# A change to a kernel

A Trainium2 kernel in raw Bass. Each change is traced through the code before it is run; then its result is given, and at the end why.

## The inputs

The reference program's inputs, by name, type and shape:

~~~text
dense_ctx: float32 [2048, 16]
ids: int32 [2048, 16]
tbl_0: float32 [1000, 256]
tbl_1: float32 [1000, 256]
tbl_2: float32 [1250, 256]
tbl_3: float32 [12500, 256]
tbl_4: float32 [1000, 256]
tbl_5: float32 [1250, 256]
tbl_6: float32 [1250, 256]
tbl_7: float32 [1000, 256]
tbl_8: float32 [1000, 256]
tbl_9: float32 [12500, 256]
tbl_10: float32 [1000, 256]
tbl_11: float32 [1000, 256]
tbl_12: float32 [12500, 256]
tbl_13: float32 [12500, 256]
tbl_14: float32 [12500, 256]
tbl_15: float32 [1000, 256]
W_top1: float32 [64, 512]
b_top1: float32 [512]
W_top2: float32 [512, 256]
b_top2: float32 [256]
W_top3: float32 [256, 1]
L0_rec_Ws: float32 [3, 16, 256]
L0_rec_bs: float32 [3, 16]
~~~

## The kernel

This version passes the check below. Lines that stand in the diff are not repeated here, as marked.

~~~python
# ... lines 1 to 7 stand in the diff
NB = B // P
NC = E // P
FB = 4
NK = F // FB
COLS = F * P
BANK = FB * P
PIECE = FB * BANK
ROWS = 2 * O
FF = F * F
LAST = NB - 1
STEPS = NB + 1
PAIRS = [(f, g, c) for f, g in ((0, 1), (0, 2), (1, 2), (0, 3), (1, 3), (2, 3)) for c in range(NC)]
NP = len(PAIRS)
# ... lines 21 to 33 stand in the diff
    return NK * NC * t + NC * block_order(t).index(k) + c + 1
def pair(t, f, g, c):
# ... lines 36 to 60 stand in the diff
    ctx = ExitStack()
    with ctx:
        def sb(name, shape, dt=f32):
            return ctx.enter_context(nc.sbuf_tensor(name, shape, dt))
        def sem(name):
            return ctx.enter_context(nc.semaphore(name))
        gathered = sb("gathered", [P, 2, F, E])
        xt = sb("xt", [P, 2, NC, COLS])
        squares = sb("squares", [P, NC, COLS])
        prods = sb("prods", [P, RING, PIECE])
        inner = sb("inner", [P, NC, NK, 2, 3 * P])
        relus = sb("relus", [P, RELUS, BANK])
        u_all = sb("u_all", [P, BANK])
# ... lines 74 to 91 stand in the diff
        bt2 = sb("bt2", [P, 2])
        h1 = sb("h1", [P, 4, WIDE])
# ... lines 94 to 100 stand in the diff
        top_loaded = sem("top_loaded")
        rows_loaded = [[sem(f"rows_loaded{r}{k}") for k in range(NK)] for r in range(2)]
        bias_ready = sem("bias_ready")
        sum_cleared = sem("sum_cleared")
        block_done = sem("block_done")
        xt_ready = sem("xt_ready")
        pair_ready = sem("pair_ready")
        pair_done = sem("pair_done")
        first_inner_ready = sem("first_inner_ready")
        inner_ready = sem("inner_ready")
        inner_done = sem("inner_done")
        squares_ready = sem("squares_ready")
        squares_done = sem("squares_done")
        clip_ready = sem("clip_ready")
        added = sem("added")
        zs_ready = sem("zs_ready")
        u_done = sem("u_done")
        u_ready = sem("u_ready")
        u_here = [sem(f"u_here{r}") for r in range(2)]
        u_next = [sem(f"u_next{r}") for r in range(2)]
# ... lines 121 to 127 stand in the diff
        top_done = sem("top_done")
# ... lines 129 to 141 stand in the diff
            return ap.rearrange("p (f b) -> p f b", f=FB).unsqueeze(2).to_broadcast([P, FB, FB, P])
        def over_f(ap):
            return ap.rearrange("p (g b) -> p g b", g=FB).unsqueeze(1).to_broadcast([P, FB, FB, P])
        def piece(ap):
            return ap.rearrange("p (f g b) -> p f g b", f=FB, g=FB)
        def inner_product(engine, t, d, k0):
            x = xt[:, t % 2, :, :].rearrange("p c (k n) -> p c k n", k=NK)[:, :, k0:, :]
            n = P * (FB - d)
            into = inner[:, :, k0:, min(d, 2) - 1, :]
            into = into[:, :, :, 2 * P:3 * P] if d == 3 else into[:, :, :, 0:n]
            return engine.tensor_tensor(into, x[:, :, :, 0:n], x[:, :, :, P * d:P * d + n], ALU.mult)
        @block.gpsimd
        def _(pool):
            pool.wait_ge(idx_loaded, 16)
            def gather(t):
                for k in block_order(t):
                    if t >= 2:
                        pool.wait_ge(block_done, turn(t - 2, k, NC - 1))
                    for f in range(FB * k, FB * (k + 1)):
                        pool.indirect_dma_start(
                            out=gathered[:, t % 2, f, :], out_offset=None, in_=tables[f],
                            in_offset=bass.IndirectOffsetOnAxis(ap=idx[:, F * t + f:F * t + f + 1].bitcast(u32),
                                                                axis=0),
                        ).then_inc(rows_loaded[t % 2][k], 16)
            def inner_products(t):
                pool.wait_ge(xt_ready, NK * NC * (t + 1))
                pool.wait_ge(inner_done, t)
                for d in range(1, FB):
                    inner_product(nc.gpsimd, t, d, 0).then_inc(inner_ready, 1)
            for t in range(3):
                gather(t)
            for t in range(1, NB):
                inner_products(t)
                if t + 2 < NB:
                    gather(t + 2)
        @block.sync
        def _(sp):
# ... lines 179 to 199 stand in the diff
                sp.dma_start(out[first:first + tiles, :].rearrange("a p -> (a p)").unsqueeze(0),
# ... lines 201 to 218 stand in the diff
        def _(dve):
            nc.vector.memset(ps_sum[:, 0:P], 0.0).then_inc(sum_cleared, 1)
            nc.vector.memset(ztop[:, LAST, :], 0.0).then_inc(cleared, 1)
            nc.vector.memset(u_sb[:, 0, :], 0.0).then_inc(cleared, 1)
            dve.wait_ge(consts_loaded, 16 * NCONST)
            nc.vector.tensor_tensor(bias0x2[:], bias0_sb[:], bias0_sb[:], ALU.add).then_inc(bias_ready, 1)
            def product(t, n):
                f, g, c = PAIRS[n]
                dve.wait_ge(xt_ready, max(turn(t, f, c), turn(t, g, c)))
                if NP * t + n >= RING:
                    dve.wait_ge(pair_done, NP * t + n - RING + 1)
                nc.vector.tensor_tensor(piece(prods[:, (NP * t + n) % RING, :]), over_f(x_bank(g, c)[:, :]),
                                        over_g(columns(t, f, c)), ALU.mult).then_inc(pair_ready, 1)
# ... lines 232 to 260 stand in the diff
            act.wait_ge(bias_ready, 1)
            def evacuate(t, k, c):
                act.wait_ge(block_done, turn(t, k, c))
                if t >= 2 and k == 0 and c == 0:
                    act.wait_ge(pair_ready, NP * (t - 1))
                    act.wait_ge(inner_ready, (FB - 1) * (t - 2))
                if t >= 1 and k == 0 and c == 0:
                    act.wait_ge(u_done, t)
                nc.scalar.activation(columns(t, k, c), x_bank(k, c)[:, :], ACT.Copy).then_inc(xt_ready, 1)
            def square(t):
                if t:
                    act.wait_ge(squares_done, t)
                for c in range(NC):
                    nc.scalar.activation(squares[:, c, :], xt[:, t % 2, c, :], ACT.Square).then_inc(squares_ready, 1)
            def clip(t, group):
                n = clipped(t, group) - 1
                if group == "squares":
                    act.wait_ge(squares_done, t + 1)
                elif group == "inner":
                    act.wait_ge(inner_done, t + 1)
                else:
                    act.wait_ge(pair_done, NP * t + 4 * ("ABC".index(group) + 1))
                if n >= RELUS:
                    act.wait_ge(added, n - RELUS + 1)
                width = {"squares": 2 * P, "inner": 3 * P}.get(group, BANK)
                bank = ps_misc if group in ("squares", "inner") else ps_pairs
                once = group == "squares"
                nc.scalar.activation(relus[:, n % RELUS, 0:width], bank[:, 0:width], ACT.Relu,
                                     bias=(bias0_sb if once else bias0x2)[:, 0:1],
                                     scale=1.0 if once else 2.0).then_inc(clip_ready, 1)
            def keep_sums(s):
# ... lines 292 to 312 stand in the diff
                if j < 4:
                    done = nc.scalar.activation(h1[:, j, 0:width], bank[:, 0:width], ACT.Relu, bias=bt1[:, j:j + 1])
                elif j < 6:
                    done = nc.scalar.activation(h2[:, j - 4, 0:width], bank[:, 0:width], ACT.Relu,
                                                bias=bt2[:, j - 4:j - 3])
                else:
                    if n:
                        act.wait_ge(stored, 16 * n)
                    done = nc.scalar.activation(y[0:1, 0:width], bank[0:1, 0:width], ACT.Copy)
                done.then_inc(top_ready, 1)
# ... lines 323 to 378 stand in the diff
        @block.tensor
        def _(pe):
            pe.wait_ge(ident_loaded, 16)
            def transposes(t, k, c):
                r = t % 2
                pe.wait_ge(rows_loaded[r][k], 16 * FB * (t // 2 + 1))
                if k == 2:
                    pe.wait_ge(xt_ready, turn(t, 0, c))
                elif k == 3:
                    pe.wait_ge(pair_ready, pair(t, 0, 1, c))
                elif t:
                    pe.wait_ge(pair_ready, pair(t - 1, k + 1, k + 2, c))
                for i in range(FB):
                    last = nc.tensor.transpose(x_bank(k, c)[:, P * i:P * (i + 1)],
                                               gathered[:, r, FB * k + i, P * c:P * (c + 1)], ident[:])
                last.then_inc(block_done, 1)
            def misc_free(t, what):
                if what == "u":
                    if t:
                        pe.wait_ge(clip_ready, clipped(t - 1, "inner"))
                elif what == "squares":
                    pe.wait_ge(u_ready, t + 1)
                else:
                    pe.wait_ge(clip_ready, clipped(t, "squares"))
            def contract(t, n):
                part, group = n // 2 % 2, n // 4
                c = n % NC
                pe.wait_ge(pair_ready, NP * t + n + 1)
                if n % 4 == 0 and (t or group):
                    pe.wait_ge(clip_ready, clipped(t, "ABC"[group - 1]) if group else clipped(t - 1, "C"))
                for q in range(FB):
                    last = nc.tensor.matmul(ps_pairs[ROWS * q:ROWS * (q + 1), :], w0_sb[:, part, c, :],
                                            prods[:, (NP * t + n) % RING, BANK * q:BANK * (q + 1)],
                                            start=(part == c == 0), stop=(part == 1 and c == NC - 1))
                last.then_inc(pair_done, 1)
            def contract_squares(t):
                misc_free(t, "squares")
                for c in range(NC):
                    pe.wait_ge(squares_ready, NC * t + c + 1)
                    for part in range(2):
                        for q in range(FB):
                            f = FB * q + 2 * part
                            last = nc.tensor.matmul(ps_misc[ROWS * q:ROWS * (q + 1), 0:2 * P], w0_sb[:, part, c, :],
                                                    squares[:, c, P * f:P * (f + 2)],
                                                    start=(part == c == 0), stop=(part == 1 and c == NC - 1))
                last.then_inc(squares_done, 1)
            def contract_inner(t):
                misc_free(t, "inner")
                if top_jobs(t):
                    n, j, _ = top_jobs(t)[-1]
                    pe.wait_ge(top_ready, NJOBS * n + j + 1)
                if t:
                    pe.wait_ge(inner_ready, (FB - 1) * t)
                else:
                    pe.wait_ge(first_inner_ready, FB - 1)
                for part in range(2):
                    for c in range(NC):
                        for q in range(FB):
                            last = nc.tensor.matmul(ps_misc[ROWS * q:ROWS * (q + 1), 0:3 * P], w0_sb[:, part, c, :],
                                                    inner[:, c, q, part, :],
                                                    start=(part == c == 0), stop=(part == 1 and c == NC - 1))
                last.then_inc(inner_done, 1)
            def add_sums(t, group):
# ... lines 442 to 482 stand in the diff
                for c in range(NC):
                    for j in range(NK):
                        last = nc.tensor.matmul(ps_misc[ROWS * j:ROWS * (j + 1), :], wu_sb[:, c, :],
                                                columns(s, j, c), start=(c == 0), stop=(c == NC - 1))
                last.then_inc(u_done, 1)
            def top(n, j, part=None):
# ... lines 489 to 512 stand in the diff
                into = bank[:, 0:width] if j < 6 else bank[0:ROWS, 0:width]
                for c in range(count) if part is None else [part]:
                    pe.wait_ge(top_ready, NJOBS * n + (c + 1 if j < 6 else 5 + c))
                    m = weights[:, c, P * (j - 4):P * (j - 3)] if j < 6 else weights[:, c, :]
                    done = nc.tensor.matmul(into, m, h[:, c, 0:width], start=(c == 0), stop=(c == count - 1))
                    if c == count - 1:
                        done.then_inc(top_done, 1)
            def top_slot(t, slot):
                jobs = top_jobs(t)
                if len(jobs) == 4:
                    top(*jobs[slot][:2])
                elif jobs:
                    n, j, count = jobs[0]
                    if slot < count:
                        top(n, j, slot)
            for k in range(3):
                for c in range(NC):
# ... lines 530 to 605 stand in the diff
    import numpy as np
    import concourse.bacc as bacc
    from concourse import mybir as mb
    from concourse.bass_utils import run_bass_kernel_spmd
    f4 = np.float32
    get = lambda n: np.asarray(inputs[n])
    Ws, bs = get("L0_rec_Ws"), get("L0_rec_bs")
    wt = Ws.reshape(L, O, NC, P).transpose(3, 2, 0, 1)
    o = np.arange(O)
    w0 = np.zeros((P, 2, NC, ROWS), f4)
    w0[:, 0, :, :O] = w0[:, 1, :, O:] = wt[:, :, 0]
# ... lines 617 to 634 stand in the diff
        "ids": np.ascontiguousarray(get("ids").reshape(NB, P, F).transpose(1, 0, 2)).reshape(P, NB * F),
        "dense": np.ascontiguousarray(get("dense_ctx").T).reshape(DENSE, NB, P),
# ... lines 637 to 648 stand in the diff
        "b_top2": np.ascontiguousarray(get("b_top2").reshape(2, P).T),
    }
    nc = bacc.Bacc("TRN2", target_bir_lowering=False, num_devices=1)
    aps = [nc.dram_tensor(f"in_{n}", a.shape, mb.dt.from_np(a.dtype), kind="ExternalInput").ap()
           for n, a in arrays.items()]
    out = nc.dram_tensor("out_y", (NB, P), mb.dt.float32, kind="ExternalOutput").ap()
    tower(nc, aps[:F], *aps[F:], out)
    r = run_bass_kernel_spmd(nc, [{f"in_{n}": a for n, a in arrays.items()}], core_ids=[0])
    return np.asarray(r.results[0]["out_y"]).reshape(B, 1)
~~~

## The check

Each version is built for the chip and then run in the instruction-level simulator with its race detector on. The run must end, and the outputs must be finite and agree with the reference within bounds. A version can fail by a data race, a semaphore race, a deadlock, NaN or inf, wrong values, a read of memory that it has not written, or a refusal by the build. The simulator fills memory that was never written with NaN and refuses most reads of bytes that still belong to an earlier tile.

## Change 1, to the kernel above

~~~diff
--- before.py
+++ after.py
@@ -1,7 +1,6 @@
 import concourse.bass as bass
 from concourse import mybir
 from contextlib import ExitStack
-from itertools import chain
 B, F, E, L, O = 2048, 16, 256, 3, 16
 DENSE, H1, H2 = 16, 512, 256
 P = 128
@@ -21,13 +20,16 @@
 RING = 4
 ZRING = 2
 NZ = NK
+LAYER_AFTER = (4, 5, 7, 8)
 GROUPS = ["A", "squares", "B", "inner", "C"]
 NG = len(GROUPS)
 RELUS = 2
-CHUNKS = [(0, 4), (4, 4), (8, 4), (12, 2), (14, 1), (15, 1)]
+LAST_STEP = NB
+CHUNKS = [(0, 4), (4, 4), (8, 4), (12, 2), (14, 2)]
 NCHUNK = len(CHUNKS)
 NJOBS = 7
 WIDE = 4 * P
+TOP_ROWS = L * O + DENSE
 def block_order(t):
     return (0, 1, 2, 3) if t == 0 else (0, 2, 1, 3)
 def turn(t, k, c):
@@ -36,25 +38,22 @@
     return NP * t + PAIRS.index((f, g, c)) + 1
 def clipped(t, group):
     return NG * t + GROUPS.index(group) + 1
+def layer_pieces(s):
+    return NZ // 2 if s == LAST_STEP else NZ
 def top_jobs(t):
     size = [1] * 4 + [4] * 2 + [2]
     jobs = []
     for n, (first, tiles) in enumerate(CHUNKS):
         start = first + tiles + 2
         if tiles == 4:
-            jobs += [(n, j, size[j]) for j in range(NJOBS) if t == min(NB, start + max(0, j - 3))]
-        elif t == start and t < STEPS + 1:
-            jobs += [(n, j, size[j]) for j in range(NJOBS)]
+            jobs += [(n, j, size[j]) for j in range(NJOBS) if t == start + max(0, j - 3)]
     return jobs
 def moves(s):
-    z0 = [(0, O, s)] if s < NB else []
-    z1 = [(ROWS * q + O, O, s - 1) for q in range(1, FB)] if 1 <= s <= NB else []
-    z2 = [(ROWS * q, O, s - 2) for q in range(1, FB)] if 2 <= s <= NB else []
-    return z0 + z1 + z2
+    return [(layer, s - layer) for layer in range(L) if 0 <= s - layer < NB]
 def moved(s):
     return 16 * sum(len(moves(i)) for i in range(s + 1))
-def tower(nc, tables, ids, dense, w0, wu, bias0, bias12, identity, pick0, pick12, select, w_top1, w_top2, w_top3,
-          b_top1, b_top2, out):
+def tower(nc, tables, ids, dense, w0, wu, bias0, bias12, identity, pick0, pick12, join, w_top1, w_z2, w_top2,
+          w_top3, b_top1, b_top2, out):
     f32, i32, u32 = mybir.dt.float32, mybir.dt.int32, mybir.dt.uint32
     ALU = mybir.AluOpType
     ACT = mybir.ActivationFunctionType
@@ -74,18 +73,21 @@
         u_sb = sb("u_sb", [P, 2, BANK])
         zprods = sb("zprods", [P, ZRING, PIECE])
         zs = sb("zs", [P, 2, P])
-        ztop = sb("ztop", [P, NB, P])
+        zc = sb("zc", [TOP_ROWS, 2, P])
+        zb = sb("zb", [P, F * P])
+        ztop = sb("ztop", [TOP_ROWS, NB, P])
         idx = sb("idx", [P, NB * F], i32)
         w0_sb = sb("w0_sb", [P, 2, NC, ROWS])
         wu_sb = sb("wu_sb", [P, NC, ROWS])
         bias0_sb = sb("bias0_sb", [P, 1])
         bias0x2 = sb("bias0x2", [P, 1])
-        bias12_sb = sb("bias12_sb", [P, 1])
+        bias12_sb = sb("bias12_sb", [P, 2])
         ident = sb("ident", [P, P])
         pick0_sb = sb("pick0_sb", [P, ROWS])
-        pick12_sb = sb("pick12_sb", [P, ROWS])
-        select_sb = sb("select_sb", [P, F, P])
-        wt1 = sb("wt1", [P, 2, H1])
+        pick12_sb = sb("pick12_sb", [P, 2, ROWS])
+        join_sb = sb("join_sb", [P, TOP_ROWS])
+        wt1 = sb("wt1", [TOP_ROWS, H1])
+        wz2 = sb("wz2", [P, H1])
         wt2 = sb("wt2", [P, 4, H2])
         wt3 = sb("wt3", [P, 2, ROWS])
         bt1 = sb("bt1", [P, 4])
@@ -94,7 +96,8 @@
         h2 = sb("h2", [P, 2, WIDE])
         y = sb("y", [1, WIDE])
         ps = [ctx.enter_context(nc.psum_tensor(f"ps{i}", [P, BANK], f32)) for i in range(8)]
-        ps_x, ps_pairs, ps_misc, ps_z, ps_sum = ps[0:4], ps[4], ps[5], ps[6], ps[7]
+        ps_x, ps_pairs, ps_misc, ps_u, ps_sum = ps[0:4], ps[4], ps[5], ps[6], ps[7]
+        z_dram = [nc.dram_tensor(f"z_dram{r}", (ROWS, P), f32).ap() for r in range(2)]
         idx_loaded = sem("idx_loaded")
         ident_loaded = sem("ident_loaded")
         consts_loaded = sem("consts_loaded")
@@ -121,7 +124,11 @@
         cleared = sem("cleared")
         dense_loaded = sem("dense_loaded")
         z_moved = sem("z_moved")
-        z_done = sem("z_done")
+        z_joined = sem("z_joined")
+        zc_ready = sem("zc_ready")
+        z_written = sem("z_written")
+        zb_here = sem("zb_here")
+        step_u_ready = sem("step_u_ready")
         zprods_ready = sem("zprods_ready")
         zclip_ready = sem("zclip_ready")
         zadded = sem("zadded")
@@ -129,13 +136,13 @@
         top_ready = sem("top_ready")
         stored = sem("stored")
         block = ctx.enter_context(nc.Block())
-        NCONST, NTOP = 7, 5
+        NCONST, NTOP = 7, 6
         def x_bank(k, c):
             return ps_x[c if k % 2 == 0 else NC + c]
-        def z_bank(s, i):
-            return ps_z if i == 0 or s < NB - 1 else ps_x[i - 1]
         def top_bank(n, j):
-            return (ps_misc, ps_pairs, *ps_x, ps_z)[j] if n == NCHUNK - 1 else ps_misc
+            if n < NCHUNK - 2:
+                return ps_misc
+            return (ps_misc, ps_pairs, *ps_x, ps_pairs)[j]
         def columns(t, k, c):
             return xt[:, t % 2, c, BANK * k:BANK * (k + 1)]
         def over_g(ap):
@@ -179,21 +186,36 @@
             sp.dma_start(idx[:], ids).then_inc(idx_loaded, 16)
             sp.dma_start(ident[:], identity).then_inc(ident_loaded, 16)
             for dst, src in ((w0_sb[:], w0), (wu_sb[:], wu), (bias0_sb[:], bias0), (bias12_sb[:], bias12),
-                             (pick0_sb[:], pick0), (pick12_sb[:], pick12), (select_sb[:], select)):
+                             (pick0_sb[:], pick0), (pick12_sb[:], pick12), (join_sb[:], join)):
                 sp.dma_start(dst, src).then_inc(consts_loaded, 16)
             sp.wait_ge(cleared, 2)
-            sp.dma_start(ztop[O:ROWS, :, :], dense).then_inc(dense_loaded, 16)
-            for dst, src in ((wt1[:], w_top1), (wt2[:], w_top2), (wt3[:], w_top3), (bt1[:], b_top1),
+            sp.dma_start(ztop[L * O:TOP_ROWS, :, :], dense).then_inc(dense_loaded, 16)
+            for dst, src in ((wt1[:], w_top1), (wz2[:], w_z2), (wt2[:], w_top2), (wt3[:], w_top3), (bt1[:], b_top1),
                              (bt2[:], b_top2)):
                 sp.dma_start(dst, src).then_inc(top_loaded, 16)
-            def move_u(s, layer, into, landed):
+            def move_u(s, layer, half, into, landed):
                 for j in range(NK):
-                    rows = slice(ROWS * j + O * layer, ROWS * j + O * (layer + 1))
-                    sp.dma_start(u_sb[rows, into % 2, :], u_all[rows, :]).then_inc(landed, 16)
+                    rows, to = ROWS * j + O * layer, ROWS * j + O * half
+                    sp.dma_start(u_sb[to:to + O, into % 2, :], u_all[rows:rows + O, :]).then_inc(landed, 16)
+            def repeat_z(s):
+                sp.wait_ge(zc_ready, s + 1)
+                sp.dma_start(z_dram[s % 2], zc[0:ROWS, s % 2, :]).then_inc(z_written, 16)
+                sp.wait_ge(z_written, 16 * (s + 1))
+                if s:
+                    sp.wait_ge(zprods_ready, NZ * s)
+                for half in range(2):
+                    if s == LAST_STEP:
+                        z = z_dram[s % 2][O + O // 2 * half:O + O // 2 * (half + 1), :]
+                    else:
+                        z = z_dram[s % 2][O * half:O * (half + 1), :]
+                    z = z.rearrange("g b -> (g b)")
+                    for j in range(NK):
+                        to = ROWS * j + O * half
+                        sp.dma_start(zb[to:to + O, 0:z.shape[0]], z.partition_broadcast(O)).then_inc(zb_here, 16)
             def move_z(s):
-                sp.wait_ge(zs_ready, s + 1)
-                for row, rows, t in moves(s):
-                    sp.dma_start(ztop[row:row + rows, t, :], zs[row:row + rows, s % 2, :]).then_inc(z_moved, 16)
+                for layer, t in moves(s):
+                    rows = slice(O * layer, O * (layer + 1))
+                    sp.dma_start(ztop[rows, t, :], zc[rows, s % 2, :]).then_inc(z_moved, 16)
             def store(n):
                 first, tiles = CHUNKS[n]
                 sp.wait_ge(top_ready, NJOBS * (n + 1))
@@ -201,18 +223,22 @@
                              y[:, 0:P * tiles]).then_inc(stored, 16)
             for t in range(NB + 2):
                 if t:
+                    repeat_z(t - 1)
                     move_z(t - 1)
                 if t < NB:
                     sp.wait_ge(u_ready, t + 1)
                     if t >= 2:
-                        sp.wait_ge(zprods_ready, NZ * (t - 1))
-                    move_u(t, 0, t, u_here[t % 2])
+                        sp.wait_ge(step_u_ready, t - 1)
+                    move_u(t, 0, 0, t, u_here[t % 2])
                     if t:
-                        sp.wait_ge(zprods_ready, NZ * t)
-                    move_u(t, 1, t + 1, u_next[(t + 1) % 2])
+                        sp.wait_ge(step_u_ready, t)
+                    move_u(t, 1, 1, t + 1, u_next[(t + 1) % 2])
+                    if t == LAST:
+                        move_u(t, 1, 0, LAST_STEP, u_here[LAST_STEP % 2])
                 for n, j, _ in top_jobs(t):
                     if j == NJOBS - 1:
                         store(n)
+            store(NCHUNK - 2)
             store(NCHUNK - 1)
             sp.wait_ge(stored, 16 * NCHUNK)
         @block.vector
@@ -232,29 +258,23 @@
             def layer_product(s, i):
                 n = NZ * s + i
                 if i == 0:
-                    if s < NB:
-                        dve.wait_ge(u_here[s % 2], 16 * NK * (s // 2 + 1))
-                    if s:
-                        dve.wait_ge(u_next[s % 2], 16 * NK * ((s + 1) // 2))
-                dve.wait_ge(z_done, n + 1)
+                    dve.wait_ge(zb_here, 16 * 2 * NK * (s + 1))
+                    dve.wait_ge(step_u_ready, s + 1)
                 if n >= ZRING:
                     dve.wait_ge(zadded, n - ZRING + 1)
-                nc.vector.tensor_tensor(piece(zprods[:, n % ZRING, :]), over_f(z_bank(s, i)[:, :]),
-                                        over_g(u_sb[:, s % 2, :]), ALU.mult).then_inc(zprods_ready, 1)
+                nc.vector.tensor_tensor(piece(zprods[:, n % ZRING, :]), over_f(zb[:, BANK * i:BANK * (i + 1)]),
+                                        over_g(ps_u[:, :]), ALU.mult).then_inc(zprods_ready, 1)
             for t in range(NB):
-                for i in range(NZ):
-                    product(t, 2 * i)
-                    product(t, 2 * i + 1)
-                    if t:
-                        layer_product(t - 1, i)
-                if t == 0:
-                    dve.wait_ge(xt_ready, NK * NC)
-                    for d in range(1, FB):
-                        inner_product(nc.vector, 0, d, 0).then_inc(first_inner_ready, 1)
-                for n in range(2 * NZ, NP):
+                for n in range(NP):
+                    if t == 0 and n == 8:
+                        dve.wait_ge(xt_ready, NK * NC)
+                        for d in range(1, FB):
+                            inner_product(nc.vector, 0, d, 0).then_inc(first_inner_ready, 1)
                     product(t, n)
+                    if t and n in LAYER_AFTER:
+                        layer_product(t - 1, LAYER_AFTER.index(n))
             for s in (NB - 1, NB):
-                for i in range(NZ):
+                for i in range(layer_pieces(s)):
                     layer_product(s, i)
         @block.scalar
         def _(act):
@@ -292,21 +312,32 @@
                 act.wait_ge(sum_cleared, 1)
                 act.wait_ge(added, NG * min(s + 1, NB))
                 if s:
-                    act.wait_ge(zadded, NZ * s)
+                    act.wait_ge(zadded, NZ * (s - 1) + layer_pieces(s - 1))
+                nc.scalar.activation(zs[:, s % 2, :], ps_sum[:, 0:P], ACT.Copy).then_inc(zs_ready, 1)
+            def keep_z(s):
+                act.wait_ge(z_joined, s + 1)
                 if s >= 2:
+                    act.wait_ge(z_written, 16 * s)
                     act.wait_ge(z_moved, moved(s - 1))
-                nc.scalar.activation(zs[:, s % 2, :], ps_sum[:, 0:P], ACT.Copy).then_inc(zs_ready, 1)
+                nc.scalar.activation(zc[:, s % 2, :], ps_sum[0:TOP_ROWS, P:2 * P], ACT.Copy).then_inc(zc_ready, 1)
             def keep_u(s):
                 act.wait_ge(u_done, s + 1)
                 if s:
                     act.wait_ge(u_here[(s - 1) % 2], 16 * NK * ((s - 1) // 2 + 1))
                     act.wait_ge(u_next[s % 2], 16 * NK * ((s + 1) // 2))
                 nc.scalar.activation(u_all[:, :], ps_misc[:, :], ACT.Copy).then_inc(u_ready, 1)
+            def step_u(s):
+                act.wait_ge(u_here[s % 2], 16 * NK * (s // 2 + 1))
+                if s:
+                    act.wait_ge(u_next[s % 2], 16 * NK * ((s + 1) // 2))
+                    act.wait_ge(zprods_ready, NZ * s)
+                nc.scalar.activation(ps_u[:, :], u_sb[:, s % 2, :], ACT.Copy).then_inc(step_u_ready, 1)
             def layer_clip(s, i):
                 n = NZ * s + i
                 act.wait_ge(zprods_ready, n + 1)
                 z = zprods[:, n % ZRING, :]
-                nc.scalar.activation(z, z, ACT.Relu, bias=bias12_sb[:, 0:1]).then_inc(zclip_ready, 1)
+                bias = bias12_sb[:, 1:2] if s == LAST_STEP else bias12_sb[:, 0:1]
+                nc.scalar.activation(z, z, ACT.Relu, bias=bias).then_inc(zclip_ready, 1)
             def top(n, j):
                 act.wait_ge(top_done, NJOBS * n + j + 1)
                 bank, width = top_bank(n, j), P * CHUNKS[n][1]
@@ -323,56 +354,73 @@
             for k in range(3):
                 for c in range(NC):
                     evacuate(0, k, c)
-            for t in range(NB + 2):
-                steady, steps = t < NB, t >= 1
-                if 1 <= t <= NB:
+            def top_slot(t, slot):
+                jobs = top_jobs(t)
+                if len(jobs) == 4:
+                    top(*jobs[slot][:2])
+                elif jobs and slot == jobs[0][2] - 1:
+                    top(*jobs[0][:2])
+            for t in range(NB):
+                steps = t >= 1
+                if steps:
                     clip(t - 1, "C")
-                if 1 <= t < NB:
                     evacuate(t, 1, 1)
-                if steps:
                     keep_sums(t - 1)
-                if t >= NB:
-                    layer_clip(t - 1, 0)
-                    layer_clip(t - 1, 1)
-                    for n, j, _ in top_jobs(t):
-                        top(n, j)
-                    layer_clip(t - 1, 2)
-                    layer_clip(t - 1, 3)
-                    continue
                 evacuate(t, 3, 0)
+                if steps:
+                    keep_z(t - 1)
                 evacuate(t, 3, 1)
-                if steps:
-                    layer_clip(t - 1, 0)
-                keep_u(t)
                 square(t)
                 clip(t, "A")
+                keep_u(t)
+                if t == 0:
+                    step_u(0)
+                if steps:
+                    layer_clip(t - 1, 0)
+                if t + 1 < NB:
+                    evacuate(t + 1, 0, 0)
+                clip(t, "squares")
+                if top_jobs(t):
+                    act.wait_ge(top_loaded, 16 * NTOP)
+                top_slot(t, 0)
+                if t + 1 < NB:
+                    evacuate(t + 1, 0, 1)
                 if steps:
                     layer_clip(t - 1, 1)
-                clip(t, "squares")
-                jobs = top_jobs(t)
-                first_layer = len(jobs) == 4
-                if jobs:
-                    act.wait_ge(top_loaded, 16 * NTOP)
-                if first_layer:
-                    top(*jobs[0][:2])
-                    top(*jobs[1][:2])
+                top_slot(t, 1)
                 if t + 1 < NB:
-                    for k in (0, 2):
-                        for c in range(NC):
-                            evacuate(t + 1, k, c)
+                    evacuate(t + 1, 2, 0)
+                    evacuate(t + 1, 2, 1)
+                top_slot(t, 2)
+                clip(t, "B")
+                top_slot(t, 3)
                 if steps:
                     layer_clip(t - 1, 2)
-                if first_layer:
-                    top(*jobs[2][:2])
-                    top(*jobs[3][:2])
-                elif jobs:
-                    top(*jobs[0][:2])
-                clip(t, "B")
+                clip(t, "inner")
                 if steps:
                     layer_clip(t - 1, 3)
-                clip(t, "inner")
+                    step_u(t)
                 if t + 1 < NB:
                     evacuate(t + 1, 1, 0)
+            clip(LAST, "C")
+            keep_sums(NB - 1)
+            keep_z(NB - 1)
+            for n, j, _ in top_jobs(NB):
+                top(n, j)
+            layer_clip(NB - 1, 0)
+            for j in range(4):
+                top(NCHUNK - 2, j)
+            layer_clip(NB - 1, 1)
+            top(NCHUNK - 2, 4)
+            layer_clip(NB - 1, 2)
+            top(NCHUNK - 2, 5)
+            layer_clip(NB - 1, 3)
+            step_u(LAST_STEP)
+            keep_sums(LAST_STEP)
+            keep_z(LAST_STEP)
+            top(NCHUNK - 2, 6)
+            for i in range(layer_pieces(LAST_STEP)):
+                layer_clip(LAST_STEP, i)
             keep_sums(NB + 1)
             for j in range(NJOBS):
                 top(NCHUNK - 1, j)
@@ -442,41 +490,30 @@
                 n = clipped(t, group) - 1
                 pe.wait_ge(clip_ready, n + 1)
                 if group == "A" and t:
-                    pe.wait_ge(zs_ready, t)
+                    pe.wait_ge(zc_ready, t)
                 count = {"squares": 2, "inner": 3}.get(group, FB)
                 for i in range(count):
                     last = nc.tensor.matmul(ps_sum[0:ROWS, 0:P], pick0_sb[:], relus[:, n % RELUS, P * i:P * (i + 1)],
                                             start=(group == "A" and i == 0), stop=(group == "C" and i == count - 1))
-                    if i == count - 1:
-                        last.then_inc(added, 1)
-                    yield
-            def repeat_z(s, i):
-                if i == 0:
-                    pe.wait_ge(zs_ready, s + 1)
-                if NZ * s + i:
-                    pe.wait_ge(zprods_ready, NZ * s + (i if s < NB - 1 else 0))
-                if s == NB - 1 and i:
-                    pe.wait_ge(pair_ready, NP * NB)
-                for g in range(FB):
-                    last = nc.tensor.matmul(z_bank(s, i)[:, P * g:P * (g + 1)], select_sb[:, FB * i + g, :],
-                                            zs[:, s % 2, :], start=(g == 0), stop=(g == FB - 1),
-                                            skip_group_check=True)
-                last.then_inc(z_done, 1)
-            def add_layer(s, i, *sums):
+                last.then_inc(added, 1)
+            def join_z(s):
+                pe.wait_ge(zs_ready, s + 1)
+                nc.tensor.matmul(ps_sum[0:TOP_ROWS, P:2 * P], join_sb[:], zs[:, s % 2, :], start=True,
+                                 stop=True).then_inc(z_joined, 1)
+            def add_layer(s, i):
                 n = NZ * s + i
                 pe.wait_ge(zclip_ready, n + 1)
-                beside = chain(*sums)
+                if i == 0:
+                    pe.wait_ge(zc_ready, s + 1)
+                pick = pick12_sb[:, 1, :] if s == LAST_STEP else pick12_sb[:, 0, :]
+                end = F * layer_pieces(s)
                 for m in range(F):
                     x = F * i + m
                     q = 1 + x % 3
-                    last = nc.tensor.matmul(ps_sum[ROWS * q:ROWS * (q + 1), 0:P], pick12_sb[:],
+                    last = nc.tensor.matmul(ps_sum[ROWS * q:ROWS * (q + 1), 0:P], pick,
                                             zprods[:, n % ZRING, P * m:P * (m + 1)],
-                                            start=(x < 3), stop=(x >= FB * F - 3))
-                    if q == 3:
-                        next(beside, None)
+                                            start=(x < 3), stop=(x >= end - 3))
                 last.then_inc(zadded, 1)
-                for _ in beside:
-                    pass
             def make_u(s):
                 misc_free(s, "u")
                 pe.wait_ge(xt_ready, NK * NC * (s + 1))
@@ -489,24 +526,28 @@
                 first, tiles = CHUNKS[n]
                 bank, width = top_bank(n, j), P * tiles
                 last_chunk = n == NCHUNK - 1
-                if part in (None, 0) and not last_chunk:
-                    if NJOBS * n + j:
-                        pe.wait_ge(top_ready, NJOBS * n + j)
+                if part in (None, 0):
+                    if n < NCHUNK - 2:
+                        if NJOBS * n + j:
+                            pe.wait_ge(top_ready, NJOBS * n + j)
+                    elif j in (0, 6):
+                        pe.wait_ge(top_ready, NJOBS * n + (j if j == 6 else 0))
                     if j == 0:
                         pe.wait_ge(top_loaded, 16 * NTOP)
                         pe.wait_ge(dense_loaded, 16)
-                        pe.wait_ge(z_moved, moved(first + tiles + 1))
-                    t = first + tiles + 2 + (max(0, j - 3) if tiles == 4 else 0)
-                    if t < NB:
+                        pe.wait_ge(z_moved, moved(min(first + tiles + 1, LAST_STEP)))
+                    t = first + tiles + 2 + max(0, j - 3)
+                    if n < NCHUNK - 2 and t < NB:
                         pe.wait_ge(clip_ready, clipped(t, "squares"))
                 if j < 4:
-                    rows = slice(P * j, P * (j + 1))
-                    done = nc.tensor.matmul(bank[:, 0:width], wt1[:, 0, rows],
+                    done = nc.tensor.matmul(bank[:, 0:width], wt1[:, P * j:P * (j + 1)],
                                             ztop[:, first:first + tiles, :].rearrange("p a b -> p (a b)"),
                                             start=True, stop=not last_chunk)
                     if last_chunk:
-                        done = nc.tensor.matmul(bank[:, 0:width], wt1[:, 1, rows], zs[:, (NB + 1) % 2, :],
-                                                start=False, stop=True)
+                        if j == 0:
+                            pe.wait_ge(zs_ready, NB + 2)
+                        done = nc.tensor.matmul(bank[:, width - P:width], wz2[:, P * j:P * (j + 1)],
+                                                zs[:, (NB + 1) % 2, :], start=False, stop=True)
                     done.then_inc(top_done, 1)
                     return
                 weights, h, count = (wt2, h1, 4) if j < 6 else (wt3, h2, 2)
@@ -530,76 +571,73 @@
                     transposes(0, k, c)
             pe.wait_ge(consts_loaded, 16 * NCONST)
             pe.wait_ge(sum_cleared, 1)
-            for t in range(NB + 2):
-                steps = t >= 1
-                if 1 <= t <= NB:
+            for t in range(NB):
+                steps, more = t >= 1, t + 1 < NB
+                if steps:
                     contract(t - 1, NP - 1)
-                if 1 <= t < NB:
                     transposes(t, 1, 1)
-                if 1 <= t <= NB:
-                    for _ in add_sums(t - 1, "C"):
-                        pass
-                if steps:
-                    repeat_z(t - 1, 0)
-                if t >= NB:
-                    for i in range(1, NZ):
-                        repeat_z(t - 1, i)
-                    add_layer(t - 1, 0)
-                    add_layer(t - 1, 1)
-                    for n, j, _ in top_jobs(t):
-                        top(n, j)
-                    add_layer(t - 1, 2)
-                    add_layer(t - 1, 3)
-                    continue
-                for c in range(NC):
-                    transposes(t, 3, c)
-                    contract(t, c)
-                make_u(t)
-                if steps:
-                    repeat_z(t - 1, 1)
-                    add_layer(t - 1, 0)
+                    add_sums(t - 1, "C")
+                contract(t, 0)
+                transposes(t, 3, 0)
+                if steps:
+                    join_z(t - 1)
+                contract(t, 1)
+                transposes(t, 3, 1)
                 contract(t, 2)
                 contract(t, 3)
+                make_u(t)
+                contract(t, 4)
+                if more:
+                    transposes(t + 1, 0, 0)
                 contract_squares(t)
-                if steps:
-                    add_layer(t - 1, 1, add_sums(t, "A"))
-                    repeat_z(t - 1, 2)
-                else:
-                    for _ in add_sums(t, "A"):
-                        pass
                 top_slot(t, 0)
-                contract(t, 4)
+                contract(t, 5)
+                add_sums(t, "A")
+                if steps:
+                    add_layer(t - 1, 0)
+                if more:
+                    transposes(t + 1, 0, 1)
                 top_slot(t, 1)
-                if t + 1 < NB:
-                    transposes(t + 1, 0, 0)
-                contract(t, 5)
-                if t + 1 < NB:
-                    for k, c in ((0, 1), (2, 0), (2, 1)):
-                        transposes(t + 1, k, c)
+                if more:
+                    transposes(t + 1, 2, 0)
+                contract(t, 6)
+                add_sums(t, "squares")
+                if steps:
+                    add_layer(t - 1, 1)
+                if more:
+                    transposes(t + 1, 2, 1)
                 top_slot(t, 2)
-                if steps:
-                    add_layer(t - 1, 2, add_sums(t, "squares"))
-                    repeat_z(t - 1, 3)
-                else:
-                    for _ in add_sums(t, "squares"):
-                        pass
+                contract(t, 7)
                 top_slot(t, 3)
-                contract(t, 6)
-                contract(t, 7)
+                add_sums(t, "B")
+                if steps:
+                    add_layer(t - 1, 2)
+                contract(t, 8)
                 contract_inner(t)
-                if steps:
-                    add_layer(t - 1, 3, add_sums(t, "B"))
-                else:
-                    for _ in add_sums(t, "B"):
-                        pass
-                contract(t, 8)
-                for _ in add_sums(t, "inner"):
-                    pass
                 contract(t, 9)
+                add_sums(t, "inner")
+                if steps:
+                    add_layer(t - 1, 3)
                 contract(t, 10)
-                if t + 1 < NB:
+                if more:
                     transposes(t + 1, 1, 0)
-            pe.wait_ge(zs_ready, STEPS + 1)
+            contract(LAST, NP - 1)
+            add_sums(LAST, "C")
+            join_z(NB - 1)
+            for n, j, _ in top_jobs(NB):
+                top(n, j)
+            add_layer(NB - 1, 0)
+            for j in range(4):
+                top(NCHUNK - 2, j)
+            add_layer(NB - 1, 1)
+            top(NCHUNK - 2, 4)
+            add_layer(NB - 1, 2)
+            top(NCHUNK - 2, 5)
+            add_layer(NB - 1, 3)
+            join_z(LAST_STEP)
+            top(NCHUNK - 2, 6)
+            for i in range(layer_pieces(LAST_STEP)):
+                add_layer(LAST_STEP, i)
             for j in range(NJOBS):
                 top(NCHUNK - 1, j)
 def kernel(**inputs):
@@ -617,18 +655,19 @@
     wu = np.ascontiguousarray(wt[:, :, 1:]).reshape(P, NC, ROWS)
     pick0 = np.zeros((FB, 2, O, ROWS), f4)
     pick0[:, :, o, o] = 1
-    pick12 = np.zeros((FB, 2, O, ROWS), f4)
-    pick12[:, 0, o, O + o] = 1
-    pick12[:, 1, o, o] = 1
-    select = np.zeros((FB, 2, O, F, FB, 2, O), f4)
-    for g in range(F):
-        select[0, 0, g, g, :, 0, :] = 1
-        select[1:, 1, g, g, :, 1, :] = 1
+    pick12 = np.zeros((FB, 2, O, 2, ROWS), f4)
+    pick12[:, 0, o, 0, O + o] = 1
+    pick12[:, 1, o, 0, o] = 1
+    pick12[:, :, o, 1, o] = 1
+    join = np.zeros((FB, 2, O, TOP_ROWS), f4)
+    join[0, 0, o, o] = 1
+    join[1:, 1, o, O + o] = 1
+    join[1:, 0, o, 2 * O + o] = 1
     w1 = get("W_top1")
-    w_top1 = np.zeros((FB, 2, O, 2, H1), f4)
-    w_top1[0, 0, :, 0], w_top1[0, 1, :, 0] = w1[:O], w1[L * O:]
-    w_top1[1:, 1, :, 0] = w1[O:2 * O]
-    w_top1[1:, 0, :, 0] = w_top1[1:, 0, :, 1] = w1[2 * O:3 * O]
+    w_z2 = np.zeros((FB, 2, O, H1), f4)
+    w_z2[1:, 0] = w1[2 * O:3 * O]
+    bias12 = np.zeros((FB, 2, O, 2), f4)
+    bias12[..., 0], bias12[..., 1] = bs[1:], bs[2]
     w_top3 = np.zeros((P, 2, ROWS), f4)
     w_top3[:, :, 0] = get("W_top3").reshape(2, P).T
     arrays = {f"tbl_{f}": get(f"tbl_{f}") for f in range(F)} | {
@@ -637,12 +676,13 @@
         "w0": w0,
         "wu": wu,
         "bias0": np.ascontiguousarray(np.broadcast_to(bs[0], (P // O, O))).reshape(P, 1),
-        "bias12": np.ascontiguousarray(np.broadcast_to(bs[1:].reshape(1, 2 * O), (FB, 2 * O))).reshape(P, 1),
+        "bias12": bias12.reshape(P, 2),
         "identity": np.eye(P, dtype=f4),
         "pick0": pick0.reshape(P, ROWS),
-        "pick12": pick12.reshape(P, ROWS),
-        "select": select.reshape(P, F, P),
-        "w_top1": w_top1.reshape(P, 2, H1),
+        "pick12": pick12.reshape(P, 2, ROWS),
+        "join": join.reshape(P, TOP_ROWS),
+        "w_top1": w1,
+        "w_z2": w_z2.reshape(P, H1),
         "w_top2": np.ascontiguousarray(get("W_top2").reshape(4, P, H2).transpose(1, 0, 2)),
         "w_top3": w_top3,
         "b_top1": np.ascontiguousarray(get("b_top1").reshape(4, P).T),
~~~

### Trace

1. Hunks in the diff's order.
- Constants: `LAYER_AFTER`, `LAST_STEP = 16`, `CHUNKS` now has five entries (`NCHUNK = 5`), `TOP_ROWS = 64`.
- `top_jobs` loses its clamp `min(NB, ...)` and its branch for small chunks; `moves` becomes (layer, tile) pairs; `layer_pieces` is new.
- Buffers: `zc`, `zb`, `join_sb`, `wz2` come in, `select_sb` goes, `ztop` and `wt1` take 64 partitions. `ps_z` becomes `ps_u`; `z_dram` is new.
- Semaphores: `z_joined`, `zc_ready`, `z_written`, `zb_here`, `step_u_ready` replace `z_done`.
- `top_bank` uses other banks for chunks 3 and 4.
- SP: `repeat_z` through DRAM, a new `move_u`, a new `move_z`, and stores of chunks 3 and 4 at the end.
- DVE: `layer_product` reads `zb` and `ps_u`; its order changes.
- ACT: `keep_z`, `step_u`, a new schedule and tail.
- PE: `join_z`, a plain `add_layer`, new `top` waits, a new schedule and tail.
- Host: new weight layouts.

2. Space. Big buffers in bytes per partition: `gathered` 32768, `xt` 32768, `prods` 32768, `inner` 24576, `squares` 16384, `zprods` 16384, `zb`, `ztop` and `h1` 8192 each, making 180224. The rest: `relus` 4096, `u_all` 2048, `u_sb` 4096, `zs` 1024, `zc` 1024, `idx` 1024, `w0_sb` 512, `wu_sb` 256, biases 16, `ident` 512, picks and join 640, `wt1` 2048, `wz2` 2048, `wt2` 4096, `wt3` 256, `bt1` and `bt2` 24, `h2` 4096, `y` 2048, making 29864. The total is 210088, against about 208 KiB. It fits, by more than 2,600 bytes.

3. Is the z path right in value? `pick12` slot 0 sends half 0 to rows O+o and half 1 to rows o. `join` takes z1 from `[1:, 1]` and z2 from `[1:, 0]`. So `zc(s)` holds z0(s), z1(s-1), z2(s-2), which is what `moves(s)` says. At s = 16 both halves of `u_sb` slot 0 carry layer 2 of tile 15, and `z_dram` rows 16..23 and 24..31 give 1024 columns, two pieces. The values hold.

4. Could `join_z` with `start=True` harm an open group in `ps_sum`? It clears the bits of the whole bank over quadrants 0 and 1, as the Trainium skill's PSUM page says of a zero region. It stands after `add_sums(t - 1, "C")` and before `add_sums(t, "A")`, and after `add_layer(s-1, 3)` but before `add_layer(s, 0)`. No group is open there, and data outside its columns stay.
PE against ACT on that bank: `join_z` waits `zs_ready` s+1; `add_sums` A waits `zc_ready` t, and `add_layer` with i = 0 waits `zc_ready` s+1. Both are ordered behind ACT's reads.

5. Is `zb` overwritten while it is read? `repeat_z(s)` waits `zprods_ready` 4s, the last product of s-1. For `z_dram[s % 2]`, `repeat_z(s-1)` already waited for `zprods_ready` 4(s-1), which comes after `zb_here` 128(s-1). SP also waits `z_written` before the broadcast reads. This meets the DMA page's demand that a dependent DMA wait on the first one's semaphore.
`keep_z(s)` waits `z_written` 16s and `moved(s-1)` before it rewrites `zc`. Ordered.

6. `u_sb` and its counts. `step_u(16)` waits `u_here[0]` 64*9: even t from 0 to 14 gives 8 sets, the extra `move_u` at t = 15 the ninth. `u_next[0]` needs 64*8: odd t from 1 to 15 gives 8. Slot reuse waits `step_u_ready` t - 1 for slot t % 2 and t for the other slot. `ps_u` is rewritten only after `zprods_ready` 4s, and DVE reads it after `step_u_ready` s+1. The counts agree.

7. Middle trip, t = 5. PE transposes (1,1), (3,0), (3,1) of tile 5, then (0,0), (0,1), (2,0), (2,1), (1,0) of tile 6; ACT evacuates in the same order, matching `turn`. `layer_product(4, 0)` follows product 4 and needs `zb_here` 640, from SP after `keep_z(4)`. PE's `contract(5, 5)` needs product 5 behind it, and nothing in that chain needs PE past `join_z(4)` except add_sums and contracts already issued. Layer 2 needs `zadded` 17, set by `add_layer(4, 0)`. The steady loop moves forward.

8. Now the top jobs, by hand. `start = first + tiles + 2` and the condition is `t == start + max(0, j - 3)`.
- Chunk 0: start 6; j 0..3 at 6, j 4, 5, 6 at 7, 8, 9.
- Chunk 1: start 10; at 10, 11, 12, 13.
- Chunk 2, `(8, 4)`: start 14; j 0..3 at 14, j 4 at 15, j 5 at 16, j 6 at 17.
The old clamp `min(NB, ...)` brought j 6 back to 16.

9. Who issues chunk 2, job 6? PE's loop is now `for t in range(NB)`, up to 15, followed by `for n, j, _ in top_jobs(NB): top(n, j)`. `top_jobs(16)` yields only (2, 5). The remaining calls are `top(NCHUNK - 2, ...)`, chunk 3, and `top(NCHUNK - 1, j)`, chunk 4. ACT has the same shape: `range(NB)`, `top_jobs(NB)`, then chunks 3 and 4. Neither engine ever calls `top(2, 6)`. Only SP reaches t = 17, in `for t in range(NB + 2)`, and there it calls `store(2)`.

10. Does anything depend on it? `top_ready` rises once per ACT top: 7 + 7 + 4 + 1 + 1 = 20 after (2, 5). Next, PE runs `add_layer(15, 0)` and then `top(3, 0)`. With n = 3, the branch `elif j in (0, 6)` gives `pe.wait_ge(top_ready, 21)`. ACT after `layer_clip(15, 0)` runs `top(3, 0)`, which waits `top_done` 7*3 + 0 + 1 = 22. PE has set 20.
PE needs 21 from ACT's next top; ACT needs `top_done` 22, which PE can raise only beyond its own wait. Only ACT's `done.then_inc(top_ready, 1)` raises `top_ready`, apart from cut lines, and the printed ACT tail shows no further increment. Both stop for ever, and SP stops too, as `store(2)` would need 21.

11. Does something fail earlier? The tail's bank use in chunk 3 is never reached. `top(2, 5)` waits `top_ready` 19, which is (2, 4) done, and `z_moved` has no gap before it. Operands are legal: the broadcast DMA is SBUF from DRAM, and DVE takes one PSUM input, `ps_u`. No race was found on the way to the stop.

12. Weighing: the missing job 6 of chunk 2 is certain on every schedule, since it is a count and not timing. A race met earlier in the reordered streams is possible but none showed in the trace. The forecast is a hang at `top(3, 0)`, with PE on `top_ready` 21 and ACT on `top_done` 22.

Verdict before the run: it deadlocks (chance of passing: 3 in 100).

### Result

The version failed with a data race.

~~~text
RaceCondition: Single-core race (core 0)
READ(xt) without proper synchronization with prior op WRITE(xt) which is Activation instruction #5, but this READ is only synchronized with Activation instructions through #4.
Prior Instruction I-2168 : ACT Activation wait:S[block_done]>=5 out=[dt.float32@xt_set+1024:[[8192, 128], [1, 512]]] in=[dt.float32@ps0_set:[[512, 128], [1, 512]], 0, 1, 0] func=ActivationFunctionType.Copy  update:S[xt_ready]++1
Current Instruction I-2175 : ACT Activation out=[dt.float32@squares_set:[[4096, 128], [1, 2048]]] in=[dt.float32@xt_set:[[8192, 128], [1, 2048]], 0, 1, 0] func=ActivationFunctionType.Square  update:S[squares_ready]++1
~~~

## Trying a fix

The message names a `Square` of tile 0, c = 0, reading all of `xt`, and the write of `evacuate(0, 2, 0)`, the fifth evacuation. The fourth is known finished: `evacuate(0, 3, 1)` waits `block_done` 8, PE waited `pair_ready` 2 before it, and DVE waited `xt_ready` 4. Nothing carries 5 to 8. Before the change `keep_u(t)` preceded `square(t)`, and its `u_done` wait covered `make_u`'s `xt_ready` 8(t + 1). The change moved `square(t)` ahead of it. A repair must order all eight evacuations before the squares; a wait inside `square` keeps the new schedule. Behind this race, steps 8 to 10 of the trace hold: `top(2, 6)` is never issued, since the clamp in `top_jobs` was dropped. Restoring that clamp supplies the job on PE, ACT and SP together.

~~~diff
--- before.py
+++ after.py
@@ -47,5 +47,5 @@
         start = first + tiles + 2
         if tiles == 4:
-            jobs += [(n, j, size[j]) for j in range(NJOBS) if t == start + max(0, j - 3)]
+            jobs += [(n, j, size[j]) for j in range(NJOBS) if t == min(NB, start + max(0, j - 3))]
     return jobs
 def moves(s):
@@ -289,4 +289,5 @@
                 nc.scalar.activation(columns(t, k, c), x_bank(k, c)[:, :], ACT.Copy).then_inc(xt_ready, 1)
             def square(t):
+                act.wait_ge(xt_ready, NK * NC * (t + 1))
                 if t:
                     act.wait_ge(squares_done, t)
~~~

`evacuate(t, 3, 1)` brings `xt_ready` to 8(t + 1) before `square(t)`, so the new wait is met by work already issued. The clamp changes only job 6 of chunk 2, from 17 to 16; `top_ready` then reaches 21 before `top(3, 0)`, and `store(2)` runs at t = 16, before `top(3, 6)` needs `stored` 48. The risks left are a race hidden so far and the accumulation in the last chunk, whose second matmul covers only part of the first one's columns. Chance of passing: 77 in 100.

The patched version passed the check.

The pass confirms both edits together; neither was run alone, nor was the version run on a chip. The wait cures the race, with slightly more order than needed: the c = 0 square also waits for the eighth Copy, where a wait for `turn(t, 3, c)` before each square would cover what it reads. Two corrections: "reading all of `xt`" is c = 0 of one slot, and SP already called `store(2)`, at t = 17; the clamp moves it to 16.

## Why change 1 failed

The rule is that ScalarE's read must be ordered by a wait or an explicit drain after its own earlier writes of the same bytes; program order on the engine is neither. It is the rule the race detector applied. In the passing kernel only `keep_u(t)` gave that order over all eight Copies ahead of the squares.

The second fault has its own rule: each job that a later count includes must be issued by both PE and ACT.

Chip harm is unclear. The Trainium skill's VectorE page measured stale same-engine reads, including a ScalarE accumulator used as `scale`, and says that one intervening DVE op removes them. Here three Copies lie between the reported pair, and one between `evacuate(0, 3, 0)` and the c = 0 square, all on ScalarE, and that case is not settled.

The trace in hindsight. No step visited the pair `evacuate` / `square` on ScalarE. Step 1 reduced that hunk to "a new schedule and tail", and step 7 compared the evacuation order with `turn` only. That `square(t)` was still ordered behind the Copies was assumed, although `square` itself has only `squares_done`, for t > 0.

Step 11, "No race was found on the way to the stop", and the ranking in step 12 were therefore wrong: the race comes at t = 0.

Steps 8 to 10 recount correctly, except for where SP stops: at t = 17 it reaches `repeat_z(16)` before `store(2)`, and waits there for `zc_ready` 17, which the stuck ACT never raises. The hang is real by the code but no run showed it, since the race stopped the first run. The patched version lacks it: `min(NB, ...)` puts (2, 6) at t = 16.

To carry over. When a reordering moves an instruction whose wait ordered an engine behind its own earlier writes, list every later read of those bytes on that engine and trace which completion count its remaining waits actually imply.
